# A change to a kernel

A Trainium2 kernel in Tile. Each change is traced through the code before it is run; then its result is given, and at the end why.

## The inputs

The reference program's inputs, by name, type and shape:

~~~text
x: float32 [4096, 256]
adj: float32 [4096, 4096]
L0_gnn_W: float32 [256, 256]
L0_gnn_a: float32 [128, 4]
L0_gnn_bias: float32 [1, 256]
L0_gnn_res_w: float32 [256, 256]
L0_gnn_res_b: float32 [256]
L1_gnn_W1: float32 [64, 256]
L1_gnn_W2: float32 [64, 64]
L1_gnn_W3: float32 [64, 256]
L1_gnn_U1: float32 [2, 256, 256]
L1_gnn_U2: float32 [2, 256, 256]
L1_gnn_ln_g: float32 [256]
L1_gnn_ln_b: float32 [256]
~~~

## The kernel

This version passes the check below. Parts that the changes do not touch are left out, as marked.

~~~python
from contextlib import ExitStack
import concourse.bass as bass
import concourse.tile as tile
from concourse import mybir
from concourse.masks import make_identity
from concourse._compat import with_exitstack
F32 = mybir.dt.float32
I32 = mybir.dt.int32
I16 = mybir.dt.int16
U8 = mybir.dt.uint8
BF16 = mybir.dt.bfloat16
F16 = mybir.dt.float16
# ... lines 13 to 16 left out
AX = mybir.AxisListType
PSUM = bass.MemoryType.PSUM
DRAM = bass.MemoryType.DRAM
P = 128
# ... lines 21 to 24 left out
STEPS = 2
# ... lines 26 to 33 left out
def rsqrt_of(nc, pool, var, eps, name):
    std = pool.tile(list(var.shape), F32, tag="std", name=f"std{name}")
    nc.scalar.activation(std, var, AF.Sqrt, bias=eps)
    def rest():
        r = pool.tile(list(var.shape), F32, tag="rstd", name=f"rstd{name}")
# ... lines 39 to 41 left out
def rsqrt_by_exp(nc, eng, pool, var, eps, name):
    def tiny(tag):
        return pool.tile(list(var.shape), F32, tag=tag, name=f"{tag}{name}")
# ... lines 45 to 63 left out
def tile_graph_layers(
    ctx: ExitStack,
    tc: tile.TileContext,
    x: bass.AP,
    xT: bass.AP,
    adjT: bass.AP,
    W: bass.AP,
    a: bass.AP,
    bias: bass.AP,
    res_w: bass.AP,
    res_b: bass.AP,
    W1T: bass.AP,
    W2T: bass.AP,
    W3T: bass.AP,
    U1T: bass.AP,
    U2T: bass.AP,
    ln_g: bass.AP,
    ln_b: bass.AP,
    out: bass.AP,
):
    nc = tc.nc
    N = x.shape[0]
    NT = N // P
    assert N <= 4096 and N % 1024 == 0
    nc.scalar.preload_act_table_set("natural_log_exp_and_others")
    const = ctx.enter_context(tc.tile_pool(name="const", bufs=1))
    dram = ctx.enter_context(tc.tile_pool(name="dram", bufs=1, space=DRAM))
# ... lines 91 to 94 left out
    feats = ctx.enter_context(tc.tile_pool(name="feats", bufs=1))
    def room(name, dtype=F32):
        return feats.tile([P, NT, D + 2], dtype, tag="xf", name=name)
    xf = room("xf")[:, :, : D + 1]
# ... lines 99 to 102 left out
        return const.tile([P, N], dtype, tag="kT", name=name)
    landing, kT = keys("landing", F32), []
    def load_weights():
        nc.sync.dma_start(w1, W1T.rearrange("(c p) a -> p c a", p=P))
        for k in range(2):
            nc.sync.dma_start(w2[:, k, :], W2T)
            nc.sync.dma_start(w3[:, :, k, :], W3T.rearrange("(c p) a -> p c a", p=P))
    x1_d = dram.tile([N, D], F32, name="x1_d")
# ... lines 111 to 117 stand in the diff
    adj32_d = dram.tile([N, N], F32, name="adj32_d")
    high_d = dram.tile([STEPS, N, D], F16, name="high_d")
    low_d = dram.tile([STEPS, N, D], F32, name="low_d")
    narrow = const.tile([P, 1], F32, name="narrow")
    graph_attention(
        tc, x, xT, adjT, W, a, bias, res_w, res_b, ident, eps, w3, landing,
        lambda: kT.append(keys("kT")) or kT[0], xf, x1_d, src_d, mask_d, adj_d, narrow, load_weights,
    )
# ... lines 126 to 132 stand in the diff
        xf = room("xf_again")[:, :, : D + 1]
        landing = keys("landing_again", F32)
        graph_attention(
            tc, x, xT, adjT, W, a, bias, res_w, res_b, ident, eps, w3, landing, None, xf, x1_d, src_d,
            mask_d, adj_d, None, None,
        )
        nucleus_general(
            tc, adjT, w1, w2, w3, landing, U1T, U2T, ln_g, ln_b, ident, eps, xf, x1_d, xf1_d, out
# ... lines 141 to 144 left out
def graph_attention(
    ctx, tc, x, xT, adjT, W, a, bias, res_w, res_b, ident, eps, w3, landing, keys, xf, x1_d, src_d,
    mask_d, adj_d, narrow, load_more,
):
    nc = tc.nc
    N = x.shape[0]
    NT = N // P
    NB = N // 512
    HN = N // 2
    HT = HN // P
    HB = HN // 512
    E_BUFS = 4
    MASK_BUFS = 9
    by_factors = narrow is not None
    one = ctx.enter_context(tc.tile_pool(name="g_one", bufs=1))
# ... lines 160 to 162 left out
    def shorten(b):
        rows, cols = slice(b * 512, (b + 1) * 512), slice(HN, N)
        nc.gpsimd.dma_start(adj_d[rows, cols], adjT[rows, cols])
    turn = one.tile([P, 1], U8, name="turn")
    nc.gpsimd.memset(xf[:, :, D : D + 1], 1.0)
# ... lines 168 to 182 left out
    for h in range(H):
        rows = slice((h % 2) * F, (h % 2 + 1) * F)
# ... lines 185 to 189 left out
    more = two.tile([P, 4, F], F32, tag="part", name="more").rearrange("p q f -> p (q f)")
    nc.sync.dma_start(added, bias.to_broadcast([P, D]))
    nc.sync.dma_start(more, res_b.to_broadcast([P, D]))
# ... lines 193 to 207 left out
    for c in range(2):
        cols = slice(c * P, (c + 1) * P)
        nc.vector.tensor_tensor(rw[:, c, cols], rw[:, c, cols], ident, ALU.add)
# ... lines 211 to 223 left out
    def sources(half):
# ... lines 225 to 235 left out
        for k, slope in enumerate((1.0 - NEG_SLOPE, -NEG_SLOPE) if by_factors else (None,)):
# ... lines 237 to 258 left out
    def project_evict(t):
# ... lines 260 to 262 left out
        if by_factors and t % 4 == 3:
            ts = slice(t - 3, t + 1)
            for k, slope in enumerate((1.0, NEG_SLOPE)):
# ... lines 266 to 281 left out
        ext = two.tile([P, 4 * H], F32, tag="part", name="ext")
# ... lines 283 to 285 left out
        ext_all = two.tile([P, 4 * H], F32, tag="part", name="ext_all")
# ... lines 287 to 304 left out
    class Flat:
        def __init__(self):
            self.js = [j for j in range(NT) if j % 16 not in WITH_FLAT]
# ... lines 308 to 347 left out
    kept = []
    class Keys:
        def __init__(self, b):
            self.b = b
# ... lines 352 to 386 left out
    class Head:
        def __init__(self, half, h):
            self.half, self.h, self.id = half, h, f"{half}_{h}"
            self.cols = slice(half * HN, (half + 1) * HN)
            self.t0 = half * HT
            self.oT, self.op, self.rest = {}, {}, {}
# ... lines 393 to 420 left out
        def add(self, b):
            part = self.op[b // 2][:, :, (b % 2) * F : (b % 2 + 1) * F]
            t = two.tile([P, 4, F], F32, tag="part", name=f"part{self.id}_{b}")
# ... lines 424 to 426 left out
            tiles = slice(self.t0 + b * 4, self.t0 + (b + 1) * 4)
# ... lines 428 to 433 left out
    class Piece:
        def __init__(self, head, j):
            self.head, self.j, self.id = head, j, f"{head.id}_{j}"
            self.rows = slice(j * P, (j + 1) * P)
            self.less = by_factors and j % 16 not in WITH_FLAT
# ... lines 439 to 441 left out
                self.adj = two.tile([P, HN], F32, tag="adj", name=f"adj{self.id}", bufs=3)
# ... lines 443 to 460 left out
        def turn_mask(self):
            if self.head.h == 0 and not self.less:
                words = self.mask.bitcast(I32)
                nc.vector.tensor_scalar(words, words, BITS_OF_ONES, None, ALU.bitwise_xor)
                nc.sync.dma_start(mask_d[self.rows, self.head.cols], self.mask)
# ... lines 466 to 476 left out
                self.other = two.tile([P, HN], F32, tag="adj", name=f"other{self.id}", bufs=3)
# ... lines 478 to 503 left out
        def product(self):
# ... lines 505 to 510 left out
            parts = [
# ... lines 512 to 515 left out
            for k, at, weights, b in parts:
# ... lines 517 to 525 left out
    def at(time, part, *args):
        plan.append((time, len(plan), part, args))
    def carry_out():
        for _, _, part, args in sorted(plan, key=lambda e: e[:2]):
            part(*args)
        plan.clear()
    time = 0
# ... lines 533 to 535 left out
    at(-19.5, sources, 0)
# ... lines 537 to 543 left out
    at(NT - 8 if by_factors else -17, sources, 1)
    at(NT + 20 if by_factors else -16, bounds)
    for head in heads:
# ... lines 547 to 572 left out
        for b in range(HB):
            at(time + 4.9 + b, head.add, b)
            if head.h == H - 1:
# ... lines 576 to 580 left out
                parts = Keys(head.half * HB + b)
                at(time + 8.5 + k, parts.transpose)
                at(time + 9.7 + k, parts.copy)
                at(time + 10.6 + k, parts.product)
                at(time + 11.8 + k, parts.evict)
                at(time + 12.3 + k, parts.evict_rest)
# ... lines 587 to 591 left out
CHUNK = 128
# ... lines 593 to 600 left out
START, SLOPE = 0.2, -2.65
ALONE = (0.04, 0.025)
SCALE = 2.0**11
TOL = 1e-5
FEW = 8
EASY = 28
HARD = 5
ROOM = HARD * P
# ... lines 609 to 615 stand in the diff
    NT = N // P
    NB = N // 512
    NC = N // CHUNK
    JC = 4
    one = ctx.enter_context(tc.tile_pool(name="f_one", bufs=1))
    two = ctx.enter_context(tc.tile_pool(name="f_two", bufs=2))
    big = ctx.enter_context(tc.tile_pool(name="f_big", bufs=3))
    tiny = ctx.enter_context(tc.tile_pool(name="f_tiny", bufs=3))
    ps = ctx.enter_context(tc.tile_pool(name="f_tr", bufs=5, space=PSUM))
    ps_one = ctx.enter_context(tc.tile_pool(name="f_ps", bufs=1, space=PSUM))
    us = []
    for k, u in enumerate((U1T, U2T)):
# ... lines 628 to 632 left out
    nc.sync.dma_start(gb[:, 0, :], ln_g.to_broadcast([P, D]))
    nc.sync.dma_start(gb[:, 1, :], ln_b.to_broadcast([P, D]))
# ... lines 635 to 641 left out
    small = filled("small", 1e-6)
    ones = filled("ones", 1.0)
    def row(name, values):
        t = one.tile([P, len(values)], F32, name=name)
        for k, v in enumerate(values):
            nc.gpsimd.memset(t[:, k : k + 1], v)
        return t
    gains = [
        row(f"gains{n}", [down for _, down, _ in e] + [e[-1][2]]) for n, e in enumerate(EST)
    ]
    aims = [
        row(f"aims{n}", [aim for aim, _, _ in e] + list(SHARES) * n) for n, e in enumerate(EST)
    ]
    xa = one.tile([P, NT, D + 1], F32, name="xa")
    nc.gpsimd.memset(xa[:, :, D : D + 1], 1.0)
# ... lines 657 to 666 left out
    OWN = NT - EASY
    FIRST = OWN + HARD
# ... lines 669 to 675 left out
    def spare(length):
        nonlocal free
        part = w[:, free : free + length]
        free += length
        return part
    diags = [spare(FEW * P).rearrange("p (k c) -> p k c", k=FEW) for _ in range(2)]
    hx = spare(HARD * D).rearrange("p (b d) -> p b d", d=D)
    before = spare(P)
    every = spare(P)
    gathered = [
        p3[:, k * FEW * D : (k + 1) * FEW * D].rearrange("p (k d) -> p k d", d=D) for k in range(2)
    ]
    nc.gpsimd.memset(every, 1.0)
    nc.gpsimd.affine_select(
        before, every, pattern=[[1, P]], compare_op=ALU.is_gt, fill=0.0, base=0, channel_multiplier=-1
    )
    sums_before = [one.tile([P, FEW + 1], F32, name=f"sums_before{k}") for k in range(2)]
    for t in sums_before:
# ... lines 694 to 707 stand in the diff
    fits = one.tile([P, 1], F32, name="fits")
    def transposed(src, name):
        tp = ps.tile([P, 512], F32, tag="tr", name=f"tp_{name}")
        for c in range(2):
            nc.tensor.transpose(tp[:, c * P : (c + 1) * P], src[:, c * P : (c + 1) * P], ident)
        def copy():
            t = two.tile([P, 2, P], F32, tag="xt", name=f"t_{name}", bufs=3)
# ... lines 715 to 717 left out
    class Parts:
        def __init__(self, n, i, src):
            self.n, self.i, self.src = n, i, src
# ... lines 721 to 726 left out
        def second(self):
            nc.gpsimd.tensor_tensor(self.scaled, self.scaled, self.high, ALU.subtract)
            rows = slice(self.i * P, (self.i + 1) * P)
            nc.sync.dma_start(high_d[self.n, rows], self.high)
            nc.sync.dma_start(low_d[self.n, rows], self.scaled)
    def lengthen(i):
        rows = slice(i * P, (i + 1) * P)
        nc.scalar.dma_start(adj32_d[rows], adjT[rows])
    def load_parts(n):
        if n == 0:
            low.append(room("low", F32R))
# ... lines 738 to 740 left out
        for b in range(NB):
            rows, ts = slice(b * 512, (b + 1) * 512), slice(b * 4, (b + 1) * 4)
            for part, dram in ((high, high_d), (words, low_d)):
                nc.sync.dma_start(
                    part[:, ts, :D], dram[n, rows].rearrange("(q p) d -> p q d", p=P)
                )
    def keys(b):
        xt = []
        for c in range(2):
            tp = ps.tile([P, 512], F32, tag="tr", name=f"tpk{b}_{c}")
            for q in range(4):
                nc.tensor.transpose(
                    tp[:, q * P : (q + 1) * P], xa[:, b * 4 + q, c * P : (c + 1) * P], ident
                )
            t = two.tile([P, 512], F32, tag="at", name=f"xkt{b}_{c}", bufs=3)
# ... lines 756 to 765 left out
        part = kT[:, b * 512 : (b + 1) * 512]
        nc.scalar.copy(part, kp)
        nc.vector.tensor_tensor(part[DA:], kp[DA:, :], part[DA:], ALU.subtract)
    class RowTile:
        def __init__(self, n, i, hard=None):
            self.n, self.i, self.hard = n, i, hard
            self.id = f"{n}_{i}" if hard is None else f"{n}_h{hard}"
            self.cur = xa if n else xf
            self.at = FIRST + i if n else i - EASY if hard is None else OWN + hard
            self.own = hx[:, hard, :] if hard is not None else self.cur[:, i, :]
            self.est = EST[n]
        def tiny(self, tag, cols=1, bufs=None):
            return tiny.tile([P, cols], F32, tag=tag, name=f"{tag}{self.id}", bufs=bufs)
        def front_transpose(self):
            self.xt_copy = transposed(self.own, f"x{self.id}")
        def front_copy(self):
            self.xt = self.xt_copy()
        def front_q1(self):
            qp = ps_one.tile([P, 512], F32, tag="misc", name=f"qp{self.id}")
# ... lines 785 to 793 left out
        def front_q(self):
            qp = ps_one.tile([P, 512], F32, tag="misc", name=f"qq{self.id}")
# ... lines 796 to 802 left out
        def front_q_rest(self):
            nc.vector.tensor_tensor(self.q[:, 1], self.qp, self.q[:, 0], ALU.subtract)
# ... lines 805 to 825 left out
        def top(self):
            self.ntop = self.tiny("ntop")
            src = self.p if self.n else self.cand
            nc.vector.tensor_reduce(self.ntop, src, AX.X, ALU.max, negate=True)
# ... lines 830 to 832 left out
        def spread(self, k):
            cols = slice(k * N // 2, (k + 1) * N // 2)
            nc.scalar.activation(
                junk_s,
                self.p[:, cols],
# ... lines 838 to 842 left out
        def exp(self, k):
            cols = slice(k * N // 2, (k + 1) * N // 2)
            nc.scalar.activation(
                self.p[:, cols],
                self.p[:, cols],
# ... lines 848 to 899 left out
        def estimate_half(self):
            cols = self.p[:, N // 2 :]
# ... lines 902 to 934 left out
        def move(self, k):
            last = k == len(self.est) - 1
# ... lines 937 to 1034 left out
        def select(self):
            nc.vector.scalar_tensor_tensor(
                self.p, self.p, self.e, self.p, ALU.is_ge, ALU.mult
            )
        def cut(self, k):
            for c in range(k * NC // 4, (k + 1) * NC // 4):
                cols = slice(c * CHUNK, (c + 1) * CHUNK)
                nc.vector.match_replace(
                    w[:, cols], self.cand[:, c * TOP : (c + 1) * TOP], w[:, cols], 0.0
                )
            cols = slice(k * N // 4, (k + 1) * N // 4)
            nc.gpsimd.tensor_tensor(self.p[:, cols], self.p[:, cols], w[:, cols], ALU.subtract)
# ... lines 1047 to 1059 left out
            at = two.tile([P, 512], F32, tag="at", name=f"at{self.id}_{b}", bufs=3)
# ... lines 1061 to 1065 left out
        def product(self, b):
            at = self.a_t.pop(b)
            if b == 0:
                self.ap = ps_one.tile([P, 512], F32, tag="ap", name=f"ap{self.id}")
# ... lines 1070 to 1079 left out
            self.ax = two.tile([P, D + 1], F32, tag="rows", name=f"ax{self.id}", bufs=3)
            nc.scalar.copy(self.ax, self.ap[:, : D + 1])
        def product_out(self):
# ... lines 1083 to 1086 left out
            if self.n == STEPS - 1:
                xa2 = self.ax[:, :D]
                nc.scalar.activation(xa2, xa2, AF.Copy, scale=rs)
                nc.sync.dma_start(xa2_d[self.i * P : (self.i + 1) * P, :], xa2)
            elif self.hard is None:
                nc.scalar.activation(xa[:, self.i, :D], self.ax[:, :D], AF.Copy, scale=rs)
            else:
                rows = self.ax[:, :D]
                nc.scalar.activation(rows, rows, AF.Copy, scale=rs)
                nc.gpsimd.indirect_dma_start(
                    xa1_d,
                    bass.IndirectOffsetOnAxis(ap=hard_ids[:, self.hard : self.hard + 1], axis=0),
# ... lines 1099 to 1101 left out
    class EasyTile(RowTile):
        def __init__(self, i):
            self.n, self.i, self.id = 0, i, f"e{i}"
            self.own, self.hard = xf[:, i, :], None
            self.k = i % 2
# ... lines 1107 to 1124 left out
        def mass_half(self, k):
            cols = slice(k * N // 2, (k + 1) * N // 2)
            nc.scalar.activation(
                junk_s, self.p[:, cols], AF.Exp, bias=self.ntop, accum_out=self.sums[:, k : k + 1]
# ... lines 1129 to 1132 left out
        def weights(self):
            sb = sums_before[self.k]
            nc.vector.tensor_tensor_scan(
                sb[:, 1:], self.pe, minus.to_broadcast([P, FEW]), 0.0, ALU.add, ALU.max
# ... lines 1137 to 1143 left out
            nc.vector.scalar_tensor_tensor(
                wt, sb[:, :FEW], goal, self.pe, ALU.is_lt, ALU.mult, accum_out=mass
            )
            nc.vector.tensor_scalar(
                is_hard[:, self.i : self.i + 1], sb[:, FEW:], goal, None, ALU.is_lt
# ... lines 1149 to 1152 left out
            nc.vector.tensor_tensor(
                self.diag,
                ident.rearrange("p (o c) -> p o c", o=1).to_broadcast([P, FEW, P]),
                wt.rearrange("p (k o) -> p k o", o=1).to_broadcast([P, FEW, P]),
                ALU.mult,
            )
        def gather(self, k):
            nc.gpsimd.indirect_dma_start(
                gathered[self.k][:, k, :],
                None,
                x1_d,
                bass.IndirectOffsetOnAxis(ap=self.ti[:, k : k + 1].bitcast(I32), axis=0),
            )
        def add(self):
            self.ap = ps_one.tile([P, 512], F32, tag="ap", name=f"ap{self.id}")
# ... lines 1168 to 1170 left out
                    self.diag[:, k, :],
                    gathered[self.k][:, k, :],
                    start=k == 0,
                    stop=k == FEW - 1,
                )
        def store(self):
            rows = two.tile([P, D + 1], F32, tag="rows", name=f"ax{self.id}", bufs=3)[:, :D]
# ... lines 1178 to 1215 stand in the diff
        )
    def load_xa(b):
        nc.sync.dma_start(
            xa[:, b * 4 : (b + 1) * 4, :D],
            xa1_d[b * 512 : (b + 1) * 512, :].rearrange("(q p) d -> p q d", p=P),
        )
    class Mix:
        def __init__(self, n, i):
            self.n, self.i, self.id = n, i, f"{n}_{i}"
            self.adj, self.in_parts = {}, True
        def load(self, jc):
            cols = slice(self.i * P, (self.i + 1) * P)
            def rows_of(src, dtype, length, tag, bufs):
                js = slice(jc * JC * P, (jc * JC + length) * P)
# ... lines 1230 to 1232 left out
                nc.sync.dma_start(
                    t.bitcast(F32) if dtype == F32R else t,
                    src[js, cols].rearrange("(j p) i -> p j i", p=P),
# ... lines 1236 to 1244 left out
        def times(self, adj, j, start=False, stop=False):
            if self.in_parts:
                parts = [low[0][:, j, :], high[:, j, :]]
            else:
                parts = [xf[:, j, :]]
            for k, (a, part) in enumerate(zip(adj, parts)):
                nc.tensor.matmul(
# ... lines 1252 to 1255 left out
                    stop=stop and k == len(parts) - 1,
                )
        def mix(self, jc):
            if jc == 0:
                self.rp = ps_one.tile([P, 512], F32, tag="rp", name=f"rp{self.id}")
# ... lines 1261 to 1266 left out
            self.fx = two.tile([P, D + 1], F32, tag="rows", name=f"fx{self.id}", bufs=3)
            nc.scalar.copy(self.fx, self.rp[:, : D + 1])
        def done(self):
# ... lines 1270 to 1273 left out
            if self.n < STEPS - 1:
                nc.sync.dma_start(xf1_d[self.i * P : (self.i + 1) * P, :], rows)
                self.parts = Parts(1, self.i, rows)
                self.parts.first()
        def done_parts(self):
            if self.n < STEPS - 1:
                self.parts.second()
        def out_load(self):
            rows = slice(self.i * P, (self.i + 1) * P)
            self.xa2 = two.tile([P, D], F32, tag="xa2", name=f"xa2b{self.id}", bufs=1)
            nc.sync.dma_start(self.xa2, xa2_d[rows, :])
        def out_load_f(self):
            rows = slice(self.i * P, (self.i + 1) * P)
            self.xa2 = None
            self.xf1 = two.tile([P, D], F32, tag="xf1", name=f"xf1b{self.id}", bufs=1)
            nc.sync.dma_start(self.xf1, xf1_d[rows, :])
        def out_load_x(self):
            rows = slice(self.i * P, (self.i + 1) * P)
            self.res = two.tile([P, D], F32, tag="res", name=f"res{self.id}", bufs=2)
            nc.sync.dma_start(self.res, x1_d[rows, :])
        def out_transpose(self, k):
            src = xa[:, self.i, :D] if k == 2 else (self.xf1, self.fx[:, :D], None, self.xa2)[k]
# ... lines 1296 to 1298 left out
        def out_product(self, k):
            if k == 0:
                self.zp = ps_one.tile([P, 512], F32, tag="misc", name=f"zp{self.id}")
# ... lines 1302 to 1340 left out
    def each(name, *ks):
        return [(name, k) for k in ks]
    NEEDS = (
        dict(
            tops=lambda k: [("logits_evict", k[1])],
            top=lambda k: each("tops", *range(8)),
            exp=lambda k: each("tops", *range(8)) + each("spread", *k),
            exp_cand=lambda k: ["top"],
            scalars=lambda k: each("spread", 0, 1) + each("exp", 0, 1),
            scalars2=lambda k: ["scalars", "exp_cand"],
            estimate=lambda k: ["scalars2"] if k[0] == 0 else each("move", k[0] - 1),
            final=lambda k: ["lift"],
            sort=lambda k: ["final"] if k[0] == 0 else each("sort", k[0] - 1),
            edge=lambda k: each("sort", ROUNDS[0] - 1),
# ... lines 1355 to 1357 left out
        dict(
            top=lambda k: each("logits_evict", *range(8)),
            exp=lambda k: each("spread", *k),
            scalars=lambda k: each("spread", 0, 1) + each("exp", 0, 1),
            scalars2=lambda k: ["scalars"],
            estimate=lambda k: ["scalars2"] if k[0] == 0 else each("move", k[0] - 1),
            final=lambda k: ["lift"],
            tops=lambda k: ["final"],
            sort=lambda k: each("tops", *range(8)) if k[0] == 0 else each("sort", k[0] - 1),
            edge=lambda k: each("sort", ROUNDS[1] - 1),
            inside=lambda k: ["edge"],
            cut=lambda k: ["inside"],
            product_transpose=lambda k: each("cut", *range(4)),
        ),
    )
    BOTH = dict(
        logits=lambda k: ["front_q_rest"],
        spread=lambda k: ["top"],
        product_evict=lambda k: each("product", *range(8)),
        product_out=lambda k: ["product_evict"],
        best=lambda k: each("logits_evict", *range(8)),
# ... lines 1379 to 1381 left out
        weights=lambda k: ["exps"] + each("mass_half", 0, 1),
        gather=lambda k: ["find"],
        add=lambda k: each("gather", *range(FEW)) + ["weights"],
        store=lambda k: ["add"],
        mix=lambda k: each("load", *k),
        evict=lambda k: each("mix", *range(8)),
        done=lambda k: ["evict"],
        out_transpose=lambda k: (["out_load_f"], ["done"], [], ["out_load"])[k[0]],
        out_sum=lambda k: each("out_product", 3) + ["out_load_x"],
# ... lines 1391 to 1394 left out
    def at(time, part, *args, does=None, needs=()):
        owner, name = getattr(part, "__self__", None), part.__name__
        mine = getattr(owner, "id", None)
        def key(entry):
            entry, k = (entry, ()) if isinstance(entry, str) else (entry[0], (entry[1],))
            return type(owner), mine, entry, k
        table = {**BOTH, **(NEEDS[owner.n] if isinstance(owner, RowTile) else {})}
        needs = list(needs)
        if owner is not None and name in table:
            needs += [key(entry) for entry in table[name](args)]
        own = (type(owner), mine, name, args[-1:] if name == "tops" else args)
        plan.append((time, len(plan), part, args, (does, own), needs))
    T1 = dict(
# ... lines 1408 to 1410 left out
        lag=0.218, out=0.344, qt=0.253, q1=0.460, q2=0.612, q3=0.680, space=0.125, apart=0.250, split=0.300, copy=0.011, block=0.001, late=0.001, qlate=0.001,
    )
    T2 = dict(top=0.474, spread0=0.655, spread1=0.568, exp0=0.655, exp1=0.583, scalars=0.750, scalars2=0.774, est0=0.798, join0=0.810, move0=0.832, join1=0.945, move1=1.091, est2=1.179, join2=1.232, move2=1.461, lift=1.520, final=1.648, tops=1.651, sort=1.843, edge=1.977, inside=2.135, cut=2.221, product=2.354, lag=0.090, out=0.060, qt=-0.048, q1=0.440, q2=0.457, q3=0.528, space=0.067, apart=0.074, mix=0.576, copy=0.045, late=0.001, qlate=0.001, olate=0.001, block=0.001, gap=0.072)
    def carry_out():
        for _, _, part, args, does, needs in sorted(plan, key=lambda e: e[:2]):
            for need in needs:
                assert need in done, (does, need)
            part(*args)
            done.update(does)
        plan.clear()
    def place_product(t, time, T):
# ... lines 1422 to 1427 left out
        at(time + 8 * space + T["out"], t.product_out, does=("rows", t.id))
    def place_queries(t, time, T):
        at(time + T["qt"], t.front_transpose, needs=[("own", t.id)] if t.hard is not None else ())
# ... lines 1431 to 1436 left out
    def place_mix(m, time, length):
        for jc in range(8):
            at(time + (jc - 3.5) * length / 8, m.load, jc)
            at(time + jc * (length - T2["gap"]) / 8 + T2["gap"], m.mix, jc, needs=[("parts", m.n)] if m.in_parts else ())
        at(time + length - 0.02, m.evict, does=("mixed", m.n, m.i))
        at(time + length + 0.12, m.done)
        at(time + length + 0.24, m.done_parts, does=("part", m.n + 1, m.i))
    def place_first(t, time):
        place_queries(t, time - 1, T1)
        for k in range(8):
            when = time + k // 2 * T1["apart"] + k % 2 * T1["block"]
            at(when + 0.01, t.logits, k, needs=[("eadd", i) for i in range(EASY if t.turn % 4 == 3 else 0)])
# ... lines 1449 to 1462 left out
        at(time + T1["lift"], t.lift, needs=[(RowTile, t.id, "move", (len(EST[0]) - 1,))])
        at(time + T1["final"], t.final, needs=[("w", t.before)] if t.before else ())
        for k in range(ROUNDS[0]):
            at(time + T1["sort"], t.sort, k, does=("w", t.id) if k == 0 else None)
        at(time + T1["edge"], t.edge)
        at(time + T1["select"], t.select)
        place_product(t, time + T1["product"], T1)
    def place_parts(i, time):
        parts = Parts(0, i, xf[:, i, :D])
        at(time, parts.first)
        at(time + 0.06, parts.second, does=("part", 0, i))
        at(time + 0.1, lengthen, i, does=("long", i))
# ... lines 1475 to 1481 stand in the diff
        place_queries(t, time, T)
        for k in range(8):
            at(time + k * T["space"] + 0.005, t.logits, k)
            at(time + k * T["space"] + T["copy"], t.logits_evict, k)
        at(time + T["best"], t.best)
        at(time + T["find"], t.find)
        at(time + T["mass0"], t.mass_half, 0)
        at(time + T["mass1"], t.mass_half, 1)
        at(time + T["exps"], t.exps)
        free = [("eadd", t.i - 2)] if t.i > 1 else ()
        at(time + T["weights"], t.weights, does=("flags", t.i), needs=free)
        for k in range(FEW):
# ... lines 1494 to 1505 stand in the diff
            when = time + k // 2 * T2["apart"] + k % 2 * T2["block"]
            at(when + 0.01, t.logits, k)
            at(when + T2["copy"], t.logits_evict, k)
        at(time + T2["top"], t.top)
        for k in range(2):
            at(time + T2[f"spread{k}"], t.spread, k)
            at(time + T2[f"exp{k}"], t.exp, k)
        at(time + T2["scalars"], t.scalars)
        at(time + T2["scalars2"], t.scalars2)
        for k in range(len(EST[1])):
            if k:
                at(time + T2[f"move{k - 1}"] + 0.002, t.estimate_half, does=("est", t.id, k) if k == 1 else None)
            if k != 1:
                at(time + T2[f"est{k}"], t.estimate, k, does=("est", t.id, k))
            at(time + T2[f"join{k}"], t.join, k, does=("join", t.id, k), needs=[("est", t.id, k)])
            at(time + T2[f"move{k}"], t.move, k, needs=[("join", t.id, k)])
        at(time + T2["lift"], t.lift, needs=[("join", t.id, len(EST[1]) - 1), (RowTile, t.id, "move", (len(EST[1]) - 1,))])
        at(time + T2["final"], t.final, needs=[("w", f"1_{t.i - 1}")] if t.i else ())
# ... lines 1524 to 1529 left out
        for k in range(4):
            at(time + T2["cut"] + 0.04 * k, t.cut, k, does=("w", t.id) if k == 3 else None)
        place_product(t, time + T2["product"], T2)
    def place_out(m, time):
        at(time + 0.03, m.out_load, needs=[("rows", f"1_{m.i}")])
# ... lines 1535 to 1542 left out
        at(time + 0.74, m.out_stats)
        at(time + 0.92, m.out_store)
    mixes = [[Mix(n, i) for i in range(NT)] for n in range(STEPS)]
    first = list(mixes[0])
    engines = mybir.EngineType
    with tc.manual_schedule(
        engines={engines.PE, engines.Activation, engines.DVE, engines.Pool}
    ):
# ... lines 1551 to 1559 stand in the diff
        dense += [RowTile(0, i) for i in range(EASY + 3, NT)]
# ... lines 1561 to 1571 stand in the diff
        for b in range(EASY // 4):
            at(end + 3 + TE["xa"] + b * TE["xa_each"], load_xa, b, does=("xa", b), needs=[("rows", f"0_h{k}") for k in range(HARD)] + [("rows", f"e{i}") for i in range(4 * b, 4 * b + 4)])
        for k in range(3):
            first[0].in_parts = False
            place_mix(first.pop(0), TE["mix"] + TE["stretch"] * k, TE["stretch"])
        for s in (end, end + 1, end + 2):
            first[0].in_parts = False
            place_mix(first.pop(0), s + TE["tail"], 1)
        carry_out()
        for b in range(NB):
            at(-2 + b / NB, keys, b, needs=[("xa", b) if 4 * b < EASY else ("rows", f"0_{NT - 1}")])
        first[0].in_parts = False
        place_mix(first.pop(0), -2, 1)
        at(-0.8, load_parts, 0, does=("parts", 0), needs=[(kind, i) if kind == "long" else (kind, 0, i) for i in range(NT) for kind in ("part", "long")] + [("rows", t.id) for t in dense])
        for i in range(NT):
            place_second(RowTile(1, i), i)
        time = 0.0
        while first:
            place_mix(first.pop(0), time, T2["mix"])
            time += T2["mix"]
        at(time + 0.45, load_parts, 1, does=("parts", 1), needs=[("part", 1, i) for i in range(NT)] + [("mixed", 0, i) for i in range(NT)])
        time += 0.5
        free = 0.0
        for i, m in enumerate(mixes[1]):
            time = max(time, i + 3.4)
            place_mix(m, time, T2["mix"])
            time += T2["mix"]
# ... lines 1599 to 1606 left out
    nc.vector.tensor_tensor(all_m, all_m, all_e, ALU.subtract)
# ... lines 1608 to 1614 left out
    nc.vector.tensor_tensor(hard_ok, hard_ok, unused, ALU.max)
    nc.vector.tensor_copy(checks[:, SEARCHED:], fits)
    nc.vector.tensor_reduce(count, checks, AX.X, ALU.add)
    nc.vector.tensor_tensor(count, count, narrow, ALU.mult)
    cp = ps_one.tile([P, 512], F32, tag="misc", name="cp")
    nc.tensor.matmul(cp[:1, :1], count, ones, start=True, stop=True)
    nc.vector.tensor_scalar(
        flag[0:1, :], cp[:1, :1], -1.0, float((SEARCHED + 1) * P), ALU.mult, ALU.add
    )
@with_exitstack
def nucleus_general(
    ctx, tc, adjT, w1, w2, w3, kT, U1T, U2T, ln_g, ln_b, ident, eps, xf, x1_d, xf1_d, out
):
    nc = tc.nc
    N = out.shape[0]
    NT = N // P
    NB = N // 512
    JC = 4
    one = ctx.enter_context(tc.tile_pool(name="n_one", bufs=1))
    two = ctx.enter_context(tc.tile_pool(name="n_two", bufs=2))
    three = ctx.enter_context(tc.tile_pool(name="n_three", bufs=3))
    tiny = ctx.enter_context(tc.tile_pool(name="n_tiny", bufs=8))
    ps_lg = ctx.enter_context(tc.tile_pool(name="n_lg", bufs=2, space=PSUM))
    ps_tr = ctx.enter_context(tc.tile_pool(name="n_tr", bufs=2, space=PSUM))
    ps_one = ctx.enter_context(tc.tile_pool(name="n_ps", bufs=1, space=PSUM))
    us = []
    for k, u in enumerate((U1T, U2T)):
# ... lines 1642 to 1646 left out
    nc.sync.dma_start(gb[:, 0, :], ln_g.to_broadcast([P, D]))
    nc.sync.dma_start(gb[:, 1, :], ln_b.to_broadcast([P, D]))
# ... lines 1649 to 1652 left out
    xa = one.tile([P, NT, D + 1], F32, name="xa")
    nc.gpsimd.memset(xa[:, :, D : D + 1], 1.0)
# ... lines 1655 to 1663 left out
    def keys(cur, n):
        for b in range(NB):
# ... lines 1666 to 1682 left out
            rows = slice(half * DA, (half + 1) * DA)
            nc.vector.tensor_copy(kT[rows, at * 512 : (at + 1) * 512], kp[rows, :])
    class RowTile:
        def __init__(self, n, i):
            self.n, self.i, self.id = n, i, f"{n}_{i}"
            self.cur = xa if n else xf
        def front_transpose(self):
            self.xt = transposed(self.cur[:, self.i, :], f"x{self.id}", "xt", 5)
        def front_q1(self):
            qp = ps_one.tile([P, 512], F32, tag="misc", name=f"qp{self.id}")
# ... lines 1693 to 1698 left out
        def front_q(self):
            qp = ps_one.tile([P, 512], F32, tag="misc", name=f"qq{self.id}")
# ... lines 1701 to 1705 left out
        def front_logits(self):
            self.p = three.tile([P, N], F32, tag="p", name=f"p{self.id}")
            for b in range(NB):
                half, at = divmod(b, NB // 2)
                rows = slice(half * DA, (half + 1) * DA)
# ... lines 1711 to 1754 left out
        def select(self):
# ... lines 1756 to 1770 left out
            keep = tie
# ... lines 1772 to 1783 left out
                at = three.tile([P, 512], F32, tag="at", name=f"at{self.id}_{b}")
# ... lines 1785 to 1803 left out
        def out_products(self):
            i, s = self.i, self.id
            self.res = two.tile([P, D], F32, tag="res", name=f"res{s}", bufs=3)
            nc.sync.dma_start(self.res, x1_d[i * P : (i + 1) * P, :])
            parts = [
# ... lines 1809 to 1813 left out
            self.zp = ps_one.tile([P, 512], F32, tag="misc", name=f"zp{s}")
# ... lines 1815 to 1848 left out
    def diffuse(pair):
        i0, s = pair[0].i, pair[0].id
        cols = slice(i0 * P, (i0 + 2) * P)
# ... lines 1852 to 1854 left out
            adj = two.tile([P, JC, 2 * P], F32, tag="adj", name=f"adj{s}_{jc}")
# ... lines 1856 to 1879 left out
    for n in range(STEPS):
        last = n == STEPS - 1
# ... lines 1882 to 1888 left out
        tiles = [RowTile(n, i) for i in range(NT)]
        t0 = tiles[0]
        for part in (
            t0.front_transpose, t0.front_q1, t0.front_q, t0.front_logits, t0.front_exp, t0.front_scale
        ):
# ... lines 1894 to 1897 left out
        for s in range(NT + 3):
            at = {}
            def place(k, part):
# ... lines 1901 to 1935 left out
def kernel(**inputs):
# ... lines 1937 to 1966 left out
    args.append(nc.dram_tensor("out_y", x.shape, F32, kind="ExternalOutput").ap())
# ... lines 1968 to 1971 left out
~~~

## The check

Each version is built for the chip and then run in the instruction-level simulator with its race detector on. The run must end, and the outputs must be finite and agree with the reference within bounds. A version can fail by a data race, a semaphore race, a deadlock, NaN or inf, wrong values, a read of memory that it has not written, or a refusal by the build. The simulator fills memory that was never written with NaN and refuses most reads of bytes that still belong to an earlier tile. Tile gives a tile its slot at its first write; tiles of one tag take their slots in the order in which the code first writes them, while other ready work may be reordered; a deadlock over slots is found when the kernel is built. The race detector takes semaphore waits and drains, with what follows from them, as order. Queue order serves between TensorE's matmuls and transposes, except in the row-tile case below; on another engine it does not order a compute instruction's write after an earlier compute instruction's read, whatever the distance. It also counts as data races, when nothing orders them, two engines on one PSUM bank and 32-partition quadrant, reads included; two matmuls from different row tiles of one tiling mode into one bank and quadrant; and two Pool instructions in which different Q7 cores both read or both write the same 16 partitions, the cores being counted from each operand's start partition. A wait on an engine's compute instruction covers its earlier compute instructions. Most reads of SBUF or PSUM bytes last written under another tensor's name are refused, padding included.

## Change 1, to the kernel above

~~~diff
--- before.py
+++ after.py
@@ -111,7 +111,6 @@
     xf1_d = dram.tile([N, D], F32, name="xf1_d")
     xa2_d = dram.tile([N, D], F32, name="xa2_d")
     xa1_d = dram.tile([N + P, D], F32, name="xa1_d")
-    list_d = dram.tile([ROOM + P, 1], I32, name="list_d")
     src_d = dram.tile([2, H, N], F32, name="src_d")
     mask_d = dram.tile([N, N], U8, name="mask_d")
     adj_d = dram.tile([N, N], FP8, name="adj_d")
@@ -126,7 +125,7 @@
     flag = const.tile([P, 1], I32, name="flag")
     nucleus_layer(
         tc, adjT, adj_d, adj32_d, high_d, low_d, w1, w2, w3, kT[0], U1T, U2T, ln_g, ln_b, ident, eps,
-        xf, room, x1_d, xf1_d, xa2_d, xa1_d, list_d, narrow, flag, out,
+        xf, room, x1_d, xf1_d, xa2_d, xa1_d, narrow, flag, out,
     )
     missed = nc.values_load(flag[0:1, 0:1], min_val=0, max_val=2 * STEPS * N)
     with tc.If(missed != 0):
@@ -609,7 +608,7 @@
 @with_exitstack
 def nucleus_layer(
     ctx, tc, adjT, adj_d, adj32_d, high_d, low_d, w1, w2, w3, kT, U1T, U2T, ln_g, ln_b, ident, eps,
-    xf, room, x1_d, xf1_d, xa2_d, xa1_d, list_d, narrow, flag, out,
+    xf, room, x1_d, xf1_d, xa2_d, xa1_d, narrow, flag, out,
 ):
     nc = tc.nc
     N = out.shape[0]
@@ -694,14 +693,22 @@
         nc.gpsimd.memset(t[:, 0:1], 0.0)
     is_hard = one.tile([P, EASY], F32, name="is_hard")
     nc.gpsimd.memset(is_hard, 0.0)
-    ids = one.tile([P, EASY], I32, name="ids")
-    nc.gpsimd.iota(ids, pattern=[[P, EASY]], base=0, channel_multiplier=1)
-    dump = one.tile([P, 1], F32, name="dump")
-    nc.gpsimd.iota(dump, pattern=[[0, 1]], base=ROOM, channel_multiplier=1, allow_small_or_imprecise_dtypes=True)
-    slots = one.tile([P, EASY], I32, name="slots")
-    listed = one.tile([P, HARD], I32, name="listed")
-    nc.gpsimd.iota(listed, pattern=[[0, HARD]], base=N, channel_multiplier=1)
-    nc.sync.dma_start(list_d[:ROOM].rearrange("(b p) o -> p (b o)", p=P), listed)
+    BATCH = 7
+    def counted(name, pattern, base, step=0):
+        t = one.tile([P, pattern[0][1]], F32, name=name)
+        nc.gpsimd.iota(
+            t, pattern=pattern, base=base, channel_multiplier=step, allow_small_or_imprecise_dtypes=True
+        )
+        return t
+    ids = counted("ids", [[P, EASY]], 1, 1)
+    places = spare(P)
+    nc.gpsimd.iota(
+        places, pattern=[[1, P]], base=-ROOM, channel_multiplier=0, allow_small_or_imprecise_dtypes=True
+    )
+    steps = counted("steps", [[P, HARD - 1]], P - ROOM)
+    blocks = counted("blocks", [[1, HARD]], 0)
+    beyond = counted("beyond", [[0, 1]], N + 1, 1)
+    listed = one.tile([P, HARD], F32, name="listed")
     hard_ids = one.tile([P, HARD], I32, name="hard_ids")
     sources = one.tile([P, HARD], I32, name="sources")
     unused = one.tile([P, HARD], F32, name="unused")
@@ -1178,38 +1185,73 @@
             nc.scalar.activation(rows, self.ap[:, :D], AF.Copy, scale=self.rs)
             nc.sync.dma_start(xa1_d[self.i * P : (self.i + 1) * P, :], rows)
     class HardRows:
-        def __init__(self, part, parts):
-            self.tiles = range(part * EASY // parts, (part + 1) * EASY // parts)
-            self.last = part == parts - 1
+        def __init__(self, part):
+            self.tiles = range(part * BATCH, (part + 1) * BATCH)
+            self.cols = slice(part * BATCH, (part + 1) * BATCH)
+            self.last = part == EASY // BATCH - 1
             self.id = part
         def count(self):
             self.cp = ps_one.tile([P, 512], F32, tag="misc", name=f"hp{self.id}")
             nc.tensor.matmul(self.cp[:, :EASY], before, is_hard, start=True, stop=True)
             nc.tensor.matmul(self.cp[:, 32 : 32 + EASY], every, is_hard, start=True, stop=True)
         def place(self):
-            upto = tiny.tile([P, EASY], F32, tag="upto", name=f"upto{self.id}", bufs=1)
-            own = self.cp[:, 32 : 32 + EASY]
+            def small(tag, *dims):
+                t = tiny.tile([P, *dims], F32, tag=tag, name=f"{tag}{self.id}", bufs=1)
+                return t
+            upto, own = small("upto", EASY), self.cp[:, 32 : 32 + EASY]
             nc.vector.tensor_tensor_scan(
                 upto, own, minus.to_broadcast([P, EASY]), 0.0, ALU.add, ALU.max
             )
             if self.last:
                 nc.vector.tensor_scalar(fits, upto[:, EASY - 1 :], float(ROOM), None, ALU.is_le)
-            nc.vector.tensor_tensor(upto, upto, own, ALU.subtract)
-            nc.vector.tensor_tensor(upto, upto, self.cp[:, :EASY], ALU.add)
-            nc.vector.scalar_tensor_tensor(upto, upto, dump, is_hard, ALU.subtract, ALU.mult)
-            nc.vector.tensor_scalar(slots, upto, 0.0, dump, ALU.min, ALU.add)
-        def enter(self, t):
-            nc.gpsimd.indirect_dma_start(
-                list_d,
-                bass.IndirectOffsetOnAxis(ap=slots[:, t : t + 1], axis=0),
-                ids[:, t : t + 1],
-                None,
-            )
-    def load_list():
-        nc.sync.dma_start(hard_ids, list_d[:ROOM].rearrange("(b p) o -> p (b o)", p=P))
+            u = small("at", BATCH)
+            nc.vector.tensor_tensor(u, upto[:, self.cols], own[:, self.cols], ALU.subtract)
+            nc.vector.tensor_tensor(u, u, self.cp[:, self.cols], ALU.add)
+            nc.vector.scalar_tensor_tensor(
+                u, u, -float(ROOM), is_hard[:, self.cols], ALU.add, ALU.mult
+            )
+            nc.vector.tensor_scalar(u, u, 0.0, None, ALU.min)
+            def wide(t, n):
+                return t.rearrange("p (t o) -> p t o", o=1).to_broadcast([P, BATCH, n])
+            def tall(t, n):
+                return t.rearrange("p (o n) -> p o n", o=1).to_broadcast([P, BATCH, n])
+            passed = small("passed", BATCH, HARD - 1)
+            nc.vector.tensor_tensor(passed, wide(u, HARD - 1), tall(steps, HARD - 1), ALU.is_ge)
+            block = small("block", BATCH)
+            nc.vector.tensor_reduce(block, passed, AX.X, ALU.add)
+            nc.vector.scalar_tensor_tensor(u, block, -float(P), u, ALU.mult, ALU.add)
+            self.rows = hx.rearrange("p b d -> p (b d)")[:, : BATCH * P].rearrange(
+                "p (t c) -> p t c", c=P
+            )
+            nc.vector.tensor_tensor(self.rows, tall(places, P), wide(u, P), ALU.is_equal)
+            self.cells = small("cells", BATCH, HARD)
+            nc.vector.tensor_tensor(
+                self.cells, tall(blocks, HARD), wide(block, HARD), ALU.is_equal
+            )
+            nc.vector.tensor_tensor(
+                self.cells, self.cells, wide(ids[:, self.cols], HARD), ALU.mult
+            )
+        def enter(self):
+            for t in range(BATCH):
+                nc.tensor.matmul(
+                    self.cp[:, 64 : 64 + HARD],
+                    self.rows[:, t, :],
+                    self.cells[:, t, :],
+                    start=t == 0,
+                    stop=t == BATCH - 1,
+                )
+        def keep(self):
+            new = self.cp[:, 64 : 64 + HARD]
+            if self.id == 0:
+                nc.vector.tensor_copy(listed, new)
+            else:
+                nc.vector.tensor_tensor(listed, listed, new, ALU.add)
     def read_list():
-        nc.vector.tensor_scalar(sources, hard_ids, float(N - 1), None, ALU.min)
-        nc.vector.tensor_scalar(unused, hard_ids, float(N), None, ALU.is_ge)
+        nc.vector.tensor_scalar(sources, listed, -1.0, 0.0, ALU.add, ALU.max)
+        nc.vector.tensor_scalar(unused, listed, 0.5, None, ALU.is_lt)
+        far = tiny.tile([P, HARD], F32, tag="far", name="far", bufs=1)
+        nc.vector.tensor_scalar(far, unused, beyond, -1.0, ALU.mult, ALU.add)
+        nc.vector.tensor_tensor(hard_ids, listed, far, ALU.add)
     def load_hard(b):
         nc.gpsimd.indirect_dma_start(
             hx[:, b, :], None, x1_d, bass.IndirectOffsetOnAxis(ap=sources[:, b : b + 1], axis=0)
@@ -1475,7 +1517,7 @@
     TE = dict(
         period=0.5, qt=-0.7, q1=-0.6, q2=-0.5, q3=-0.45, qlate=0.01, space=0.055, copy=0.011, best=0.5,
         find=0.72, mass0=0.8, mass1=0.95, exps=1.02, weights=1.2, gather=1.0, each=0.03, add=1.5, store=1.62,
-        dense=0.3, listed=1.4, read=0.1, ranks=0.8, mix=0.5, stretch=4.0, parts=0.0, xa=-0.4, xa_each=0.05, tail=0.0,
+        dense=0.3, enter=0.25, ranks=0.8, mix=0.5, stretch=4.0, parts=0.0, xa=-0.4, xa_each=0.05, tail=0.0,
     )
     def place_easy(t, time):
         T = TE
@@ -1494,12 +1536,12 @@
             at(time + T["gather"] + k * T["each"], t.gather, k, needs=free)
         at(time + T["add"], t.add, does=("eadd", t.i))
         at(time + T["store"], t.store, does=("rows", t.id))
-    def place_hard(part, parts, time):
-        rows = HardRows(part, parts)
+    def place_hard(part, time):
+        rows = HardRows(part)
         at(time, rows.count, needs=[("flags", i) for i in rows.tiles])
-        at(time + 0.02, rows.place, does=("slots", part), needs=[("entered", i) for i in range(rows.tiles[0])])
-        for k, t in enumerate(rows.tiles):
-            at(time + 0.1 + TE["each"] * k, rows.enter, t, does=("entered", t), needs=[("slots", part)])
+        at(time + 0.02, rows.place)
+        at(time + TE["enter"], rows.enter)
+        at(time + TE["enter"] + 0.05, rows.keep, does=("kept", part))
     def place_second(t, time):
         place_queries(t, time - 1, T2)
         for k in range(8):
@@ -1551,9 +1593,8 @@
         E = TE["period"]
         for i in range(EASY):
             place_easy(EasyTile(i), i * E)
-        parts = 4
-        for part in range(parts):
-            place_hard(part, parts, (part + 1) * EASY // parts * E + TE["ranks"])
+        for part in range(EASY // BATCH):
+            place_hard(part, (part + 1) * BATCH * E + TE["ranks"])
         end = EASY * E
         dense = [RowTile(0, EASY + k) for k in range(3)]
         dense += [RowTile(0, None, k) for k in range(HARD)]
@@ -1561,11 +1602,10 @@
         for k, t in enumerate(dense):
             t.turn, t.before = k, k and dense[k - 1].id
             place_first(t, end + TE["dense"] + k)
-        listed_at = end + TE["listed"]
-        at(listed_at, load_list, does="list", needs=[("entered", i) for i in range(EASY)])
-        at(listed_at + TE["read"], read_list, does="read", needs=["list"])
+        listed_at = end + TE["ranks"] + TE["enter"] + 0.06
+        at(listed_at, read_list, does="read", needs=[("kept", k) for k in range(EASY // BATCH)])
         for b in range(HARD):
-            at(listed_at + TE["read"] + 0.01 + 0.03 * b, load_hard, b, does=("own", f"0_h{b}"), needs=["read"])
+            at(listed_at + 0.01 + 0.03 * b, load_hard, b, does=("own", f"0_h{b}"), needs=["read"])
         end += len(dense) + TE["dense"]
         for i in range(NT):
             place_parts(i, TE["parts"] + i * (end - 1) / NT)
~~~

### Trace

1. The diff in order.
 - `list_d` (DRAM) disappears, and so does its argument in the call and the signature.
 - Setup: `dump`, `slots` and the int `listed` go. `ids` becomes F32 through `counted` and starts at 1. `places` takes 128 more columns of `w` through `spare(P)`. `steps`, `blocks`, `beyond` and an F32 `listed` are new tiles of `one`.
 - `HardRows`: `place` now builds one-hot `rows` inside `hx` and `cells` in `tiny`. `enter` is seven matmuls into `self.cp[:, 64:69]`, and `keep` reads those columns on DVE. `load_list` goes.
 - `read_list` computes `sources`, `unused` and `hard_ids` from F32 `listed`.
 - Timing: `enter=0.25` replaces `listed` and `read`. `place_hard` has count, place, enter and keep. `read_list` needs every `("kept", k)`.

2. Removing `list_d`. The blocks removed are the initial store, the indirect scatters and `load_list`, with their DRAM dependencies. The new consumers take `listed` from SBUF. `keep` of part 0 writes all of `listed` by `tensor_copy`, parts 1 to 3 add to it, and `read_list` follows. The first reader therefore meets written bytes, and Tile tracks that tensor's dependencies.

3. Arithmetic of `place`. Here ROOM = 5 * 128 = 640. For a hard row of rank r < 640, u = r - 640, below zero, and min with 0 leaves it alone. For a row that is not hard, u = 0.
 - `steps` is -512, -384, -256, -128, so `passed` counts the floor of r/128. Rank 0 gives u = -640 and block 0; rank 130 gives u = -510 and block 1; rank 639 gives u = -1 and block 4.
 - After `u = block * -128 + u` the ranks give -640, -638 and -513. `places` runs from -640 to -513, so each matches one column: 0, 2, 127.
 - A non-hard row has u = 0, block 4, then -512, which matches nothing. Its row of `rows` is zero.
 - `cells` holds id + 1 in the block's column. The matmul `rows.T @ cells` puts id + 1 at [r % 128, r // 128]. Each slot has one contributor, so the sum is exact. The values close.

4. `read_list`. A filled slot holds id + 1, so `sources` is id, `unused` is 0, `far` is -1 and `hard_ids` is id. An empty slot holds 0, so `sources` is max(-1, 0) = 0, `unused` is 1, `far` is N + 1 + p - 1 = N + p, and `hard_ids` is N + p. `xa1_d` has N + P rows, so the scatter stays inside it.

5. Space in `w`. With D = 256 (two 128-column transposes per row tile), `spare` takes 2 * 8 * 128 = 2048, then 5 * 256 = 1280, then 128, 128 and now 128, which is 3712 columns. The start value of `free` and the width of `w` are in lines left out, so the total cannot be formed. `rows` uses 7 * 128 = 896 of the 1280 columns of `hx`.

6. Is `hx` overwritten by `load_hard` while a matmul still reads `rows`? The last `enter` is at 14.8 + 0.25 = 15.05, and `listed_at` is 14 + 0.8 + 0.25 + 0.06 = 15.11. `load_hard` is issued after `keep` through `needs=["read"]`, on the same tracked tensor `w`. No gap there.

7. PSUM flags inside `cp`. `enter` has `start=t == 0`. The Trainium skill's PSUM page states that such a matmul clears the bank's written-bits but not its data, and later ones add where bits are set. Columns 64 to 68 are overwritten first and then accumulated. Of the earlier columns, 0 to 27 and 32 to 59, `place` has read what it needs, and they are not accumulated again. The flags hold.

8. Operand legality. `tensor_tensor(u, upto..., own...)` has one PSUM input, and so does the following add with `self.cp[:, self.cols]`. `keep` reads one PSUM tensor. Broadcasts are SBUF views of three dimensions. Pool writes only the iotas. Nothing illegal is visible.

9. Lifetime of the PSUM tile. `self.cp = ps_one.tile([P, 512], F32, tag="misc", ...)` comes from `ps_one` with `bufs=1`. Tag "misc" is also used by `front_q1` (`qp{self.id}`) and `front_q` (`qq{self.id}`), with no `bufs` of their own. Banks: 5 for "tr", plus "ap", "misc" and "rp", make 8, the whole of PSUM, so "misc" has exactly one slot.
 Before the change the tile's last access was `place`, at +0.02. Now it is `keep`, at +0.30.

10. Question: does another "misc" tile get first written between count and enter? `place_hard(part, (part + 1) * BATCH * E + TE["ranks"])` with E = 0.5 gives 4.3, 7.8, 11.3 and 14.8.
 - Part 0: count 4.30, place 4.32, enter 4.55, keep 4.60.
 - `place_easy(EasyTile(i), i * E)` calls `place_queries(t, time, T)` with q1=-0.6 and q2=-0.5. Lines after the transpose in `place_queries` are left out, but the keys qt, q1, q2, q3 match `front_transpose`, `front_q1`, `front_q`, `front_q_rest` in order. Tile 10 has time 5.0: `front_q1` at 4.40 and `front_q` at 4.50.
 - Part 1: count 7.80, enter 8.05; tile 17 has time 8.5, so 7.90 and 8.00.
 - Part 2: count 11.30, enter 11.55; tile 24 has time 12.0, so 11.40 and 11.50.
 - Part 3: count 14.80, enter 15.05; dense tile 1 has time 14 + 0.3 + 1 - 1 = 14.3, q1 at 14.76 and q2 at 14.912, so `qq` falls inside.
 Every part is hit.

11. Following the collision. `carry_out` sorts by time and issues in that order, and `manual_schedule` names PE, Activation, DVE and Pool, so PE keeps this order: `hp0` count, `qp` of e10, `qq` of e10, then `enter` of part 0. The first write of `qp` e10 needs the single "misc" slot, which `hp0` releases only after all its accessors, including `enter` on PE and `keep` on DVE. `enter` stands behind `qp` on PE. So `qp` waits for `enter`, and `enter` waits behind `qp`. The `needs` assertions do not prevent this: they check plan order, not slots.

12. Could the order be altered to escape? Tiles of one tag take slots in the order of their first writes in the code, which is hp0, then qp of e10. PE is scheduled by hand. No line gives `hp` its own tag or bank.

13. Weighing. The arithmetic, `hx` reuse and index bounds close; the space in `w` is open only for want of lines. The "misc" cycle is met at part 0 on every schedule and is found while the kernel is built. The forecast is a deadlock over the PSUM slot.

Verdict before the run: it deadlocks (chance of passing: 6 in 100).

### Result

The version deadlocked.

~~~text
DeadlockException: Deadlock detected!
Tile short0_7_4_12440 (needed by I-12441, InstDMACopy from kernel.py::1275) is waiting for a slot of tag 'short' of pool 'f_two' (bufs=2); all of that tag's slots are held by short0_7_0_12415, short0_7_2_12421.
Tile res1_2_20989 (needed by I-20990, InstDMACopy from kernel.py::1335) is waiting for a slot of tag 'res' of pool 'f_two' (bufs=2); all of that tag's slots are held by res1_0_20121, res1_1_20700.
Tile low_12384 (needed by I-12387, InstDMACopy from kernel.py::751) is waiting for a slot of tag 'xf' of pool 'feats' (bufs=1); all of that tag's slots are held by xf_71.
Tile adj0_1_3_7157 (needed by I-7158, InstDMACopy from kernel.py::1275) is waiting for a slot of tag 'adj' of pool 'f_two' (bufs=3); all of that tag's slots are held by adj0_1_0_6807, adj0_1_1_6924, adj0_1_2_7041.
Tile qpe10_7197 (needed by I-7198, InstMatmult from kernel.py::793) is waiting for a slot of tag 'misc' of pool 'f_ps' (bufs=1); all of that tag's slots are held by hp0_7168.
If the tiles on a line above must be live at the same time, raise bufs= for their tag or give some of them another tag.
  line 2008, in kernel: with tile.TileContext(nc) as tc:
~~~

## Trying a fix

Steps 9 to 11 found it: `qpe10_7197`, needed by I-7198, waits for "misc" of `f_ps` (bufs=1), held by `hp0_7168`. `enter` needs a later "misc" tile, first written after `front_q_rest`; with eight banks taken, `bufs` cannot grow.

~~~diff
--- before.py
+++ after.py
@@ -1233,7 +1233,8 @@
             )
         def enter(self):
+            self.np = ps_one.tile([P, 512], F32, tag="misc", name=f"hn{self.id}")
             for t in range(BATCH):
                 nc.tensor.matmul(
-                    self.cp[:, 64 : 64 + HARD],
+                    self.np[:, :HARD],
                     self.rows[:, t, :],
                     self.cells[:, t, :],
@@ -1242,5 +1243,5 @@
                 )
         def keep(self):
-            new = self.cp[:, 64 : 64 + HARD]
+            new = self.np[:, :HARD]
             if self.id == 0:
                 nc.vector.tensor_copy(listed, new)
@@ -1518,5 +1519,5 @@
         period=0.5, qt=-0.7, q1=-0.6, q2=-0.5, q3=-0.45, qlate=0.01, space=0.055, copy=0.011, best=0.5,
         find=0.72, mass0=0.8, mass1=0.95, exps=1.02, weights=1.2, gather=1.0, each=0.03, add=1.5, store=1.62,
-        dense=0.3, enter=0.25, ranks=0.8, mix=0.5, stretch=4.0, parts=0.0, xa=-0.4, xa_each=0.05, tail=0.0,
+        dense=0.3, enter=0.3, ranks=0.8, mix=0.5, stretch=4.0, parts=0.0, xa=-0.4, xa_each=0.05, tail=0.0,
     )
     def place_easy(t, time):
~~~

`hp0` now ends with `place` at 4.32, before `qp` of e10 at 4.40. The new tile lives from 4.60 to 4.65, between e10's likely `front_q_rest` near 4.56 and e11's `front_q1` at 4.90. Parts 1 and 2 repeat this; part 3 uses 15.10 to 15.15, between dense queries at 14.98 and 15.76. No bank is added. Left-out timing lines, SBUF space and a fault hidden behind the deadlock remain risks, but passing is likely. Chance of passing: 82 in 100.

The patched version passed the check.

The run confirms that a separate "misc" tile for `enter` and `keep`, together with `enter=0.3`, ends the deadlock; it was not run on a chip. The patch cures the fault. With it `enter`, `keep`, `read_list` and `load_hard` stand 0.05 later in the plan. The printed lines do not show that the new tile must be first written after `front_q_rest`: the printed instruction of `front_q_rest` runs on DVE, and no printed line makes it wait for `enter`, so `enter` could wait for it. The place of `front_q_rest` in the plan rests on left-out lines.

## Why change 1 failed

A tile holds its slot until its last accessor, and a hand-scheduled engine does not pass over an instruction that waits. So a use placed behind another tile's first write on that engine cannot release the slot which that write needs. The rule rests on `bufs=1`, `manual_schedule` and the message. Before the change `place`, at +0.02, was the last use, ahead of the next query. The other stalled tiles likely follow from this one.

On a chip. The build stops while the instructions are being ordered, so no program exists and nothing reaches a chip.

The trace in hindsight. The verdict was right, and by the real cause. Steps 9 to 11 decided it: the bank count, the single "misc" slot, and the cycle at part 0.

Step 10 rested on left-out lines of `place_queries`, reading q1 as `front_q1`; the message bears this out for tile 10. It names part 0 alone, so the collisions of parts 1 to 3 were not shown one by one. Step 5 left the space in `w` open; the patched version keeps `places = spare(P)` and passes, so it fits. That version also keeps the `place` arithmetic, the reuse of `hx` and `read_list`.

To carry over. When a change gives a tile a later access on a hand-scheduled engine, list the first writes of other tiles of its tag that stand on that engine between the tile's own first write and that access, and check that none of them needs this tile's slot.
